# Pool-engine self-synchronisation around the ones-row memsets of the second-layer inner attention (`flip`), with a count of the top-k selections already issued

A Trainium2 kernel in raw Bass, reviewed for correctness before it was run.

## The reference

~~~python
import numpy as np
import jax
import jax.numpy as jnp
def _softmax(x, axis=-1):
    return jax.nn.softmax(x, axis=axis)
def _gelu(x):
    return jax.nn.gelu(x, approximate=True)
def _silu(x):
    return jax.nn.silu(x)
def _sigmoid(x):
    return jax.nn.sigmoid(x)
def _layernorm(x, axis=-1, eps=1e-05):
    m = jnp.mean(x, axis=axis, keepdims=True)
    v = jnp.var(x, axis=axis, keepdims=True)
    return (x - m) / jnp.sqrt(v + eps)
def _scatter_add(tgt, idx, src, axis=0):
    return tgt.at[idx].add(src)
def _segment_sum(src, seg, n):
    return jax.ops.segment_sum(src, seg, n)
kernel_name = 'mk_adaln_d2_jaxref_r4_12a803'
def setup_inputs(seed: int=0):
    np.random.seed(seed)
    _w = jnp.asarray
    def _L0_attn_setup():
        import math
        import jax, jax.numpy as jnp
        import numpy as np
        D_MODEL = 256
        NUM_HEADS = 16
        D_HEAD = D_MODEL // NUM_HEADS
        K_S = 32
        B, N = (2, 512)
        def _attn(x, Wq, bq, Wk, bk, Wv, bv, Wo, bo):
            b, n, _ = x.shape
            q = (x @ Wq.T + bq).reshape(b, n, NUM_HEADS, D_HEAD).transpose(0, 2, 1, 3)
            k = (x @ Wk.T + bk).reshape(b, n, NUM_HEADS, D_HEAD).transpose(0, 2, 1, 3)
            v = (x @ Wv.T + bv).reshape(b, n, NUM_HEADS, D_HEAD).transpose(0, 2, 1, 3)
            scores = jnp.einsum('bhqd,bhkd->bhqk', q, k) / math.sqrt(D_HEAD)
            causal = jnp.triu(jnp.ones((n, n), dtype=bool), k=1)
            neg_inf = jnp.array(-jnp.inf, dtype=scores.dtype)
            scores = jnp.where(causal, neg_inf, scores)
            vals, idx = jax.lax.top_k(scores, K_S)
            masked = jnp.full_like(scores, -jnp.inf)
            masked = jnp.put_along_axis(masked, idx, vals, axis=-1, inplace=False)
            attn = jax.nn.softmax(masked, axis=-1)
            out = jnp.einsum('bhqk,bhkd->bhqd', attn, v)
            out = out.transpose(0, 2, 1, 3).reshape(b, n, D_MODEL)
            y = out @ Wo.T + bo
            return (y, attn.mean(axis=1))
        def _reference_tuple_inner(x, Wq, bq, Wk, bk, Wv, bv, Wo, bo):
            return _attn(x, Wq, bq, Wk, bk, Wv, bv, Wo, bo)
        key = jax.random.key(seed)
        ks = jax.random.split(key, 9)
        s = 1.0 / math.sqrt(D_MODEL)
        return {'x': jax.random.normal(ks[0], (B, N, D_MODEL), dtype=jnp.float32), 'Wq': jax.random.normal(ks[1], (D_MODEL, D_MODEL), dtype=jnp.float32) * s, 'bq': jnp.zeros((D_MODEL,), dtype=jnp.float32), 'Wk': jax.random.normal(ks[2], (D_MODEL, D_MODEL), dtype=jnp.float32) * s, 'bk': jnp.zeros((D_MODEL,), dtype=jnp.float32), 'Wv': jax.random.normal(ks[3], (D_MODEL, D_MODEL), dtype=jnp.float32) * s, 'bv': jnp.zeros((D_MODEL,), dtype=jnp.float32), 'Wo': jax.random.normal(ks[4], (D_MODEL, D_MODEL), dtype=jnp.float32) * s, 'bo': jnp.zeros((D_MODEL,), dtype=jnp.float32)}
    _L0_attn_in = _L0_attn_setup()
    def _L0_ffn_setup():
        import jax, jax.numpy as jnp
        import numpy as np
        B, S, D, E = (4, 1024, 256, 8)
        key = jax.random.key(seed)
        k1, k2, k3, k4, k5 = jax.random.split(key, 5)
        scale = 1.0 / np.sqrt(D)
        return {'x': jax.random.normal(k1, (B, S, D), dtype=jnp.float32), 'Wg': jax.random.normal(k2, (D, D), dtype=jnp.float32) * scale, 'bg': jnp.zeros((D,), dtype=jnp.float32), 'We': jax.random.normal(k3, (E, D, D), dtype=jnp.float32) * scale, 'be': jnp.zeros((E, D), dtype=jnp.float32)}
    _L0_ffn_in = _L0_ffn_setup()
    _L0_c = _w((lambda *s: np.random.randn(*s).astype(np.float32) * 0.05)(4, 256))
    _L0_wmod = _w((lambda *s: np.random.randn(*s).astype(np.float32) * 0.05)(256, 6 * 256) * 256 ** (-0.5))
    def _L1_attn_setup():
        import jax, jax.numpy as jnp
        import numpy as np
        HIDDEN = 256
        NUM_HEADS = 16
        HEAD_SIZE = 64
        key = jax.random.key(seed)
        ks = jax.random.split(key, 5)
        B, S = (2, 512)
        scale = 1.0 / np.sqrt(HIDDEN)
        x = jax.random.normal(ks[0], (B, S, HIDDEN), dtype=jnp.float32)
        W_qkv = jax.random.normal(ks[1], (HIDDEN, 3 * NUM_HEADS * HEAD_SIZE), dtype=jnp.float32) * scale
        b_qkv = jnp.zeros((3 * NUM_HEADS * HEAD_SIZE,), dtype=jnp.float32)
        W_out = jax.random.normal(ks[2], (NUM_HEADS * HEAD_SIZE, HIDDEN), dtype=jnp.float32) * scale
        b_out = jnp.zeros((HIDDEN,), dtype=jnp.float32)
        return {'x': x, 'W_qkv': W_qkv, 'b_qkv': b_qkv, 'W_out': W_out, 'b_out': b_out}
    _L1_attn_in = _L1_attn_setup()
    def _L1_ffn_setup():
        import jax, jax.numpy as jnp
        import numpy as np
        B, T, C, H, E, K, F = (2, 512, 256, 16, 8, 2, 512)
        EPS = 1e-05
        def layernorm(x, w):
            m = x.mean(-1, keepdims=True)
            v = x.var(-1, keepdims=True)
            return (x - m) * jax.lax.rsqrt(v + EPS) * w
        def attention(x, c_attn_w, c_proj_w):
            b, t, c = x.shape
            hd = c // H
            q, k, v = jnp.split(x @ c_attn_w, 3, axis=-1)
            q = q.reshape(b, t, H, hd).transpose(0, 2, 1, 3)
            k = k.reshape(b, t, H, hd).transpose(0, 2, 1, 3)
            v = v.reshape(b, t, H, hd).transpose(0, 2, 1, 3)
            att = jnp.einsum('bhqd,bhkd->bhqk', q, k) / jnp.sqrt(jnp.asarray(hd, x.dtype))
            causal = jnp.tril(jnp.ones((t, t), bool))
            att = jnp.where(causal, att, jnp.asarray(-jnp.inf, att.dtype))
            att = jax.nn.softmax(att, axis=-1)
            y = jnp.einsum('bhqk,bhkd->bhqd', att, v)
            y = y.transpose(0, 2, 1, 3).reshape(b, t, c)
            return y @ c_proj_w
        def moe_mlp(x, router_w, w1, w2):
            b, t, c = x.shape
            xf = x.reshape(-1, c)
            router_logits = xf @ router_w
            probs = jax.nn.softmax(router_logits.astype(jnp.float32), axis=-1)
            rw, sel = jax.lax.top_k(probs, K)
            rw = rw / rw.sum(axis=-1, keepdims=True)
            rw = rw.astype(x.dtype)
            w1e = w1.reshape(c, E, F).transpose(1, 0, 2)
            w2e = w2.reshape(E, F, c)
            h = jax.nn.gelu(jnp.einsum('nc,ecf->enf', xf, w1e), approximate=False)
            y_all = jnp.einsum('enf,efc->nec', h, w2e)
            y_sel = jnp.take_along_axis(y_all, sel[:, :, None], axis=1)
            y = (y_sel * rw[:, :, None]).sum(axis=1)
            return y.reshape(b, t, c)
        key = jax.random.key(seed)
        ks = jax.random.split(key, 6)
        s = 0.02
        return {'x': jax.random.normal(ks[0], (B, T, C), jnp.float32), 'ln1_w': jnp.ones((C,), jnp.float32), 'c_attn_w': jax.random.normal(ks[1], (C, 3 * C), jnp.float32) * s, 'c_proj_w': jax.random.normal(ks[2], (C, C), jnp.float32) * s, 'ln2_w': jnp.ones((C,), jnp.float32), 'router_w': jax.random.normal(ks[3], (C, E), jnp.float32) * s, 'w1': jnp.clip(jax.random.normal(ks[4], (C, E * F), jnp.float32) * s, -0.06, 0.06), 'w2': jnp.clip(jax.random.normal(ks[5], (E * F, C), jnp.float32) * s, -0.06, 0.06)}
    _L1_ffn_in = _L1_ffn_setup()
    _L1_c = _w((lambda *s: np.random.randn(*s).astype(np.float32) * 0.05)(4, 256))
    _L1_wmod = _w((lambda *s: np.random.randn(*s).astype(np.float32) * 0.05)(256, 6 * 256) * 256 ** (-0.5))
    _d = {'L0_attn_x': _L0_attn_in['x'], 'L0_attn_Wq': _L0_attn_in['Wq'], 'L0_attn_bq': _L0_attn_in['bq'], 'L0_attn_Wk': _L0_attn_in['Wk'], 'L0_attn_bk': _L0_attn_in['bk'], 'L0_attn_Wv': _L0_attn_in['Wv'], 'L0_attn_bv': _L0_attn_in['bv'], 'L0_attn_Wo': _L0_attn_in['Wo'], 'L0_attn_bo': _L0_attn_in['bo'], 'L0_ffn_Wg': _L0_ffn_in['Wg'], 'L0_ffn_bg': _L0_ffn_in['bg'], 'L0_ffn_We': _L0_ffn_in['We'], 'L0_ffn_be': _L0_ffn_in['be'], 'L0_c': _L0_c, 'L0_wmod': _L0_wmod, 'L1_attn_W_qkv': _L1_attn_in['W_qkv'], 'L1_attn_b_qkv': _L1_attn_in['b_qkv'], 'L1_attn_W_out': _L1_attn_in['W_out'], 'L1_attn_b_out': _L1_attn_in['b_out'], 'L1_ffn_ln1_w': _L1_ffn_in['ln1_w'], 'L1_ffn_c_attn_w': _L1_ffn_in['c_attn_w'], 'L1_ffn_c_proj_w': _L1_ffn_in['c_proj_w'], 'L1_ffn_ln2_w': _L1_ffn_in['ln2_w'], 'L1_ffn_router_w': _L1_ffn_in['router_w'], 'L1_ffn_w1': _L1_ffn_in['w1'], 'L1_ffn_w2': _L1_ffn_in['w2'], 'L1_c': _L1_c, 'L1_wmod': _L1_wmod}
    _x0 = _d['L0_attn_x']
    _d['L0_attn_x'] = jax.random.normal(jax.random.fold_in(jax.random.key(seed), 1), (4, 1024, 256), dtype=_x0.dtype)
    del _x0
    return _d
def reference(L0_attn_x, L0_attn_Wq, L0_attn_bq, L0_attn_Wk, L0_attn_bk, L0_attn_Wv, L0_attn_bv, L0_attn_Wo, L0_attn_bo, L0_ffn_Wg, L0_ffn_bg, L0_ffn_We, L0_ffn_be, L0_c, L0_wmod, L1_attn_W_qkv, L1_attn_b_qkv, L1_attn_W_out, L1_attn_b_out, L1_ffn_ln1_w, L1_ffn_c_attn_w, L1_ffn_c_proj_w, L1_ffn_ln2_w, L1_ffn_router_w, L1_ffn_w1, L1_ffn_w2, L1_c, L1_wmod):
    def _L0_attn_ref(x, Wq, bq, Wk, bk, Wv, bv, Wo, bo):
        import math
        import jax, jax.numpy as jnp
        import numpy as np
        D_MODEL = 256
        NUM_HEADS = 16
        D_HEAD = D_MODEL // NUM_HEADS
        K_S = 32
        B, N = (2, 512)
        def _attn(x, Wq, bq, Wk, bk, Wv, bv, Wo, bo):
            b, n, _ = x.shape
            q = (x @ Wq.T + bq).reshape(b, n, NUM_HEADS, D_HEAD).transpose(0, 2, 1, 3)
            k = (x @ Wk.T + bk).reshape(b, n, NUM_HEADS, D_HEAD).transpose(0, 2, 1, 3)
            v = (x @ Wv.T + bv).reshape(b, n, NUM_HEADS, D_HEAD).transpose(0, 2, 1, 3)
            scores = jnp.einsum('bhqd,bhkd->bhqk', q, k) / math.sqrt(D_HEAD)
            causal = jnp.triu(jnp.ones((n, n), dtype=bool), k=1)
            neg_inf = jnp.array(-jnp.inf, dtype=scores.dtype)
            scores = jnp.where(causal, neg_inf, scores)
            vals, idx = jax.lax.top_k(scores, K_S)
            masked = jnp.full_like(scores, -jnp.inf)
            masked = jnp.put_along_axis(masked, idx, vals, axis=-1, inplace=False)
            attn = jax.nn.softmax(masked, axis=-1)
            out = jnp.einsum('bhqk,bhkd->bhqd', attn, v)
            out = out.transpose(0, 2, 1, 3).reshape(b, n, D_MODEL)
            y = out @ Wo.T + bo
            return (y, attn.mean(axis=1))
        def _reference_tuple_inner(x, Wq, bq, Wk, bk, Wv, bv, Wo, bo):
            return _attn(x, Wq, bq, Wk, bk, Wv, bv, Wo, bo)
        return _reference_tuple_inner(x, Wq, bq, Wk, bk, Wv, bv, Wo, bo)[0]
    def _L0_ffn_ref(x, Wg, bg, We, be):
        import jax, jax.numpy as jnp
        import numpy as np
        B, S, D, E = (4, 1024, 256, 8)
        probs = jax.nn.softmax(x @ Wg + bg, axis=-1)
        idx = jnp.argmax(probs, axis=-1)
        p = jnp.take_along_axis(probs, idx[..., None], axis=-1)[..., 0]
        e_idx = idx % We.shape[0]
        h = jax.nn.relu(jnp.einsum('bsd,edf->besf', x, We) + be[None, :, None, :])
        onehot = jax.nn.one_hot(e_idx, We.shape[0], dtype=x.dtype)
        out = jnp.einsum('besf,bse->bsf', h, onehot) * p[..., None]
        return out
    def _L1_attn_ref(x, W_qkv, b_qkv, W_out, b_out):
        import jax, jax.numpy as jnp
        import numpy as np
        HIDDEN = 256
        NUM_HEADS = 16
        HEAD_SIZE = 64
        B, S, _ = x.shape
        qkv = x @ W_qkv + b_qkv
        qkv = qkv.reshape(B, S, 3 * NUM_HEADS, HEAD_SIZE)
        Q = qkv[:, :, :NUM_HEADS, :]
        K = qkv[:, :, NUM_HEADS:2 * NUM_HEADS, :]
        V = qkv[:, :, 2 * NUM_HEADS:, :]
        scores = jnp.einsum('bqhi,bkhi->bhqk', Q, K) / jnp.sqrt(jnp.float32(HEAD_SIZE))
        mask = jnp.triu(jnp.full((S, S), -10000.0, dtype=scores.dtype), k=1)
        scores = scores + mask
        probs = jax.nn.softmax(scores, axis=-1)
        vals = jnp.einsum('bkhi,bhqk->bqhi', V, probs)
        vals = vals.reshape(B, S, NUM_HEADS * HEAD_SIZE)
        return vals @ W_out + b_out
    def _L1_ffn_ref(x, ln1_w, c_attn_w, c_proj_w, ln2_w, router_w, w1, w2):
        import jax, jax.numpy as jnp
        import numpy as np
        B, T, C, H, E, K, F = (2, 512, 256, 16, 8, 2, 512)
        EPS = 1e-05
        def layernorm(x, w):
            m = x.mean(-1, keepdims=True)
            v = x.var(-1, keepdims=True)
            return (x - m) * jax.lax.rsqrt(v + EPS) * w
        def attention(x, c_attn_w, c_proj_w):
            b, t, c = x.shape
            hd = c // H
            q, k, v = jnp.split(x @ c_attn_w, 3, axis=-1)
            q = q.reshape(b, t, H, hd).transpose(0, 2, 1, 3)
            k = k.reshape(b, t, H, hd).transpose(0, 2, 1, 3)
            v = v.reshape(b, t, H, hd).transpose(0, 2, 1, 3)
            att = jnp.einsum('bhqd,bhkd->bhqk', q, k) / jnp.sqrt(jnp.asarray(hd, x.dtype))
            causal = jnp.tril(jnp.ones((t, t), bool))
            att = jnp.where(causal, att, jnp.asarray(-jnp.inf, att.dtype))
            att = jax.nn.softmax(att, axis=-1)
            y = jnp.einsum('bhqk,bhkd->bhqd', att, v)
            y = y.transpose(0, 2, 1, 3).reshape(b, t, c)
            return y @ c_proj_w
        def moe_mlp(x, router_w, w1, w2):
            b, t, c = x.shape
            xf = x.reshape(-1, c)
            router_logits = xf @ router_w
            probs = jax.nn.softmax(router_logits.astype(jnp.float32), axis=-1)
            rw, sel = jax.lax.top_k(probs, K)
            rw = rw / rw.sum(axis=-1, keepdims=True)
            rw = rw.astype(x.dtype)
            w1e = w1.reshape(c, E, F).transpose(1, 0, 2)
            w2e = w2.reshape(E, F, c)
            h = jax.nn.gelu(jnp.einsum('nc,ecf->enf', xf, w1e), approximate=False)
            y_all = jnp.einsum('enf,efc->nec', h, w2e)
            y_sel = jnp.take_along_axis(y_all, sel[:, :, None], axis=1)
            y = (y_sel * rw[:, :, None]).sum(axis=1)
            return y.reshape(b, t, c)
        x = x + attention(layernorm(x, ln1_w), c_attn_w, c_proj_w)
        x = x + moe_mlp(layernorm(x, ln2_w), router_w, w1, w2)
        return x
    x = L0_attn_x
    mod = (_silu(L0_c) @ L0_wmod).reshape(L0_c.shape[0], 6, 1, -1)
    sa, ca, ga, sb, cb, gb = (mod[:, 0], mod[:, 1], mod[:, 2], mod[:, 3], mod[:, 4], mod[:, 5])
    ga = (2 * (ga >= 0) - 1) * jnp.maximum(jnp.abs(ga), 0.25)
    gb = (2 * (gb >= 0) - 1) * jnp.maximum(jnp.abs(gb), 0.25)
    h = _layernorm(x, axis=-1) * (1 + ca) + sa
    x = x + ga * _L0_attn_ref(h, L0_attn_Wq, L0_attn_bq, L0_attn_Wk, L0_attn_bk, L0_attn_Wv, L0_attn_bv, L0_attn_Wo, L0_attn_bo)
    h = _layernorm(x, axis=-1) * (1 + cb) + sb
    x = x + gb * _L0_ffn_ref(h, L0_ffn_Wg, L0_ffn_bg, L0_ffn_We, L0_ffn_be)
    mod = (_silu(L1_c) @ L1_wmod).reshape(L1_c.shape[0], 6, 1, -1)
    sa, ca, ga, sb, cb, gb = (mod[:, 0], mod[:, 1], mod[:, 2], mod[:, 3], mod[:, 4], mod[:, 5])
    ga = (2 * (ga >= 0) - 1) * jnp.maximum(jnp.abs(ga), 0.25)
    gb = (2 * (gb >= 0) - 1) * jnp.maximum(jnp.abs(gb), 0.25)
    h = _layernorm(x, axis=-1) * (1 + ca) + sa
    x = x + ga * _L1_attn_ref(h, L1_attn_W_qkv, L1_attn_b_qkv, L1_attn_W_out, L1_attn_b_out)
    h = _layernorm(x, axis=-1) * (1 + cb) + sb
    x = x + gb * _L1_ffn_ref(h, L1_ffn_ln1_w, L1_ffn_c_attn_w, L1_ffn_c_proj_w, L1_ffn_ln2_w, L1_ffn_router_w, L1_ffn_w1, L1_ffn_w2)
    return x
_drawn_inputs = setup_inputs
def setup_inputs(seed=0):
    import zlib
    import numpy as np
    out = dict(_drawn_inputs(seed))
    spreads = {'L0_attn_bq': (0.0, 0.642),
     'L0_attn_bk': (0.0, 0.8),
     'L0_attn_bv': (0.0, 0.296),
     'L0_attn_bo': (0.0, 0.297),
     'L0_ffn_bg': (0.0, 0.8),
     'L0_ffn_be': (0.0, 0.8),
     'L1_attn_b_qkv': (0.0, 0.1),
     'L1_attn_b_out': (0.0, 0.325),
     'L1_ffn_ln1_w': (1.0, 0.6),
     'L1_ffn_ln2_w': (1.0, 0.6)}
    factors = {'L0_ffn_Wg': 8.0,
     'L0_ffn_We': 8.0,
     'L1_ffn_c_attn_w': 8.0,
     'L1_ffn_c_proj_w': 8.0,
     'L1_ffn_router_w': 4.763,
     'L1_ffn_w1': 4.223,
     'L1_ffn_w2': 4.106}
    for name, (base, spread) in spreads.items():
        noise = np.random.default_rng([zlib.crc32(name.encode()), seed]).standard_normal(out[name].shape)
        drawn = base * np.exp(spread * noise) if base else spread * noise
        out[name] = jnp.asarray(drawn.astype(out[name].dtype))
    for name, factor in factors.items():
        out[name] = (out[name] * factor).astype(out[name].dtype)
    return out
~~~

## The kernel before

This version failed with a data race:

~~~text
RaceCondition: Serialization hazard (Pool instruction with Q7 core 6 writing SBUF partitions 96-111 then Pool instruction with Q7 core 0 writing SBUF partitions 96-111): the earlier instruction is Pool instruction #533 and engine Pool is only synchronized with Pool instructions through #531 when the current instruction issues; two Q7 cores both reading, or both writing, the same 16 SBUF partitions at the same time can corrupt data and hang the Pool engine (seen on trn2 hardware). Make the Pool engine wait for the earlier instruction's completion before it issues the current one.
Earlier instruction:
I-56142 :  PL TensorTensor wait:S[n4_var]>=2 out=[dt.float32@rstd_set+4:[[8, 128], [1, 4]]] in=[dt.float32@ve_set+4:[[8, 128], [1, 4]], dt.float32@mhalf_set:[[4, 128], [1, 4]]] op=AluOpType.pow  update:S[n4_rs]++1
Current instruction:
I-56144 :  PL Memset wait:S[a1_y]>=8 out=[dt.bfloat16@SC_set+4211200:[[43520, 2], [1, 4096]]] mode=Const constant=16256  update:S[a2_on]++1
~~~

Parts that the change does not touch are left out, as marked.

~~~python
from contextlib import ExitStack
import concourse.bass as bass
from concourse import mybir
F32 = mybir.dt.float32
BF16 = mybir.dt.bfloat16
U32 = mybir.dt.uint32
ALU = mybir.AluOpType
ACT = mybir.ActivationFunctionType
AX = mybir.AxisListType.X
P = 128
B = 4
N = 1024
D = 256
NT = N // P
KC = D // P
EPS = 1e-5
TOPK = 32
E = 8
F = 512
FC = F // P
NEG_REPLACED = -3.0e38
VC = 17
VW = 16 * VC + 16
TERMS = ((0, 0), (0, 1), (0, 2), (1, 0), (1, 1), (2, 0))
KROWS = 16 * len(TERMS)
RUNS = (((0, 3, 0, True), (48, 2, 1, True), (80, 1, 2, True)),
        ((0, 3, 0, False), (48, 2, 0, False), (80, 1, 0, False)))
class TopK:
    TILES = ((0, 7), (1, 6), (2, 5), (3, 4))
    STEPS = 64
    TICKS = 7 * 67 + 3
# ... lines 32 to 45 left out
TK = TopK()
class Wide:
    HG = 2
    GROUPS = 8
    UNITS = 16
    ORDER = (0, 2, 4, 6, 7, 5, 3, 1)
# ... lines 52 to 57 left out
WD = Wide()
class Flip:
    GROUPS = 4
    STEPS = 12
    UNITS = 4 * NT
    LATE = 20
# ... lines 64 to 82 left out
    def units_of(self, n):
        return range(4 * n, min(4 * n + 4, self.UNITS)) if n < 8 else range(0)
FL = Flip()
class Pace:
    STAGES = (("wide", 8 * 17, 0.47), ("prep", 12, 0.03), ("flip", 8 + 48, 0.21), ("moe", 64, 0.29))
# ... lines 88 to 93 left out
PC = Pace()
# ... lines 95 to 114 left out
def build(nc, x, ct, wmod, wqkv, bqk, bv, wo, bo, ffn_wg, ffn_bg, ffn_we, ffn_be, ln_w, router_w, w1, w2, out):
    ctx = ExitStack()
    with ctx:
        def sb(name, shape, dt=F32):
            return ctx.enter_context(nc.sbuf_tensor(name, shape, dt))
        def ps(name, shape, dt=F32):
            return ctx.enter_context(nc.psum_tensor(name, shape, dt))
        def sem(name):
            return ctx.enter_context(nc.semaphore(name))
        mod_dram = nc.dram_tensor("mod_rows", (B, 2, 6, D), F32, kind="Internal").ap()
        parts0 = nc.dram_tensor("parts0", (2, 3, 4, 16, 4, N), BF16, kind="Internal").ap()
        parts2 = nc.dram_tensor("parts2", (2, 3, 4, 16, 4, N), BF16, kind="Internal").ap()
# ... lines 127 to 147 left out
        X = sb("X", [P, NT, D])
        Z = sb("Z", [P, NT, D])
# ... lines 150 to 188 left out
        SC = sb("SC", [P, 21760])
# ... lines 190 to 203 left out
        XL = cut(12288, 2048).rearrange("p (t d) -> p t d", d=D)
# ... lines 205 to 226 left out
        H = [cut(2048 * i, 2048).rearrange("p (f n) -> p f n", n=512) for i in range(2)]
# ... lines 228 to 250 left out
        dvt = sem("dvt")
        ln = {n: {k: sem(f"{n}_{k}") for k in ("var", "rs", "xn")} for n in ("n0", "n1", "n2", "n3", "n4", "n5")}
        pj = {a: {k: sem(f"pj{a}_{k}") for k in ("wn", "pn", "fn", "hn", "rn", "pj", "vn", "dr")} for a in (0, 2)}
        t0 = {k: sem(f"t0_{k}") for k in ("st0", "st1", "mx", "e", "th", "vw", "k", "p", "sd", "ri", "nm", "wo", "y", "x")}
        f0 = {k: sem(f"f0_{k}") for k in ("w", "lg", "le", "nm", "se", "g", "y", "yb", "yc", "x")}
        a1 = {k: sem(f"a1_{k}") for k in ("w", "bs", "pj", "eqk", "ev", "s", "mx", "e", "ri", "nm", "wo", "y", "x")}
        a2 = {k: sem(f"a2_{k}") for k in ("d0", "st1", "st2", "st3", "on", "sm", "mt", "mh", "mf", "md", "pv", "o", "sd", "ri", "bc",
                                          "wo", "y", "x")}
        m1 = {k: sem(f"m1_{k}") for k in ("w0", "w1", "lg", "df", "e1", "h", "ge", "y", "z")}
        N_WLD = 16 * 9
        N_CONST = 17
# ... lines 262 to 264 left out
        def _(pe):
# ... lines 266 to 287 left out
            def norm(n, b):
                for idx in range(4):
                    half, c = idx // 2, idx % 2
                    if c == 0:
                        pe.wait_ge(ln[n]["xn"], b * NT + 4 * half + 4)
                    r = bank((n, b, idx))
                    for t in range(4):
# ... lines 295 to 319 left out
            def topk(b):
                s = t0
                def scores(p, c):
                    dh, hh, _, _ = TK.step(p)
# ... lines 324 to 332 left out
                def turn(p, c):
                    if c == 0:
                        pe.wait_ge(s["p"], (b * 64 + p) * 2 + 2)
                    r = bank(("t", b, p, c))
                    for blk in range(4 * c, min(4 * c + 4, 9)):
                        mm = pe.transpose(r[:, blk % 4 * P:blk % 4 * P + P], pr0[:, p % 2, blk * P:blk * P + P],
                                          ident[:, :])
# ... lines 340 to 424 left out
            def wide(b, at):
                s = a1
                def scores(G, u):
# ... lines 428 to 432 left out
                    for lo in range(0, w, 512):
                        hi = min(lo + 512, w)
                        pe.matmul(p[:, lo:hi], qm[:, j, i * P:i * P + P], kT[:, lo:hi], start=True, stop=(hi < w))
                    pe.matmul(p[:, w - P:w], identm[:, :], tri[:, 1, :], start=False, stop=True).then_inc(s["s"], 1)
                def turn(G, u):
                    i, j = WD.unit(u)
                    pe.wait_ge(s["e"], G * 16 + u + 1)
                    for c in range(WD.chunks(u)):
                        r = bank(("w", G, u, c))
                        for kb in range(4 * c, min(4 * c + 4, i + 1)):
                            mm = pe.transpose(r[:, kb % 4 * P:kb % 4 * P + P], pr[:, u % 2, kb * P:kb * P + P],
                                              ident[:, :])
# ... lines 445 to 467 left out
                for g in range(8):
                    G = b * 8 + g
# ... lines 470 to 502 left out
            def flip(b, at):
                s = a2
                G = FL.GROUPS
                pe.wait_ge(pj[2]["vn"], b * 2 + 2)
                def scores_for_max(g, u):
# ... lines 508 to 513 left out
                    w = (i + 1) * P
                    sg = stage2[g % 3]
                    for lo in range(0, w, 512):
                        hi = min(lo + 512, w)
                        pe.matmul(pA[c % 2][:, lo:hi], sg[0:KROWS, 0, j, i * P:i * P + P],
                                  sg[0:KROWS, 1, j, lo:hi], start=True, stop=(hi < w))
                    pe.matmul(pA[c % 2][:, w - P:w], identm[:, :], tri[:, 0, :], start=False, stop=True)\
                      .then_inc(s["sm"], 1)
# ... lines 522 to 538 left out
                def scores_across(g, n, j):
                    half, kb, q0, w = FL.step(n)
                    if n == 0 and j == 0:
                        pe.wait_ge(s["md"], (b * G + g + 1) * 32)
                        pe.wait_ge(s["on"], b * 3 + min(g, 2) + 1)
                    r = bank(("x", b, g, n, j))
                    sg = stage2[g % 3]
                    diag = kb * P >= half * 512
                    mm = pe.matmul(r[:, 0:w], sg[0:98, 1, j, kb * P:kb * P + P],
                                   sg[0:98, 0, j, q0:q0 + w], start=True, stop=not diag)
                    if diag:
                        mm = pe.matmul(r[:, 0:P], identm[:, :], triT[:, :], start=False, stop=True)
# ... lines 551 to 635 left out
            for b in range(B):
                at = beside(topk(b + 1) if b + 1 < B else None)
                if b + 1 < B:
                    prelude(b + 1)
                pe.wait_ge(pj[0]["vn"], min(b + 2, B) * 2)
                if b:
                    pe.wait_ge(m1["z"], b * E * NT)
                pe.wait_ge(t0["nm"], b * 8 + 8)
                project(b, [oall0[:, g, :] for g in range(4)], 4, wo0, t0, False, at)
                norm("n1", b)
                ffn(b)
                norm("n2", b)
                wide(b, at)
                project(b, oall_w, 8, wo1, a1, True, at)
                norm("n4", b)
                at("prep", 8)
                project_narrow(2, b, "n4", at)
                at("prep", 11)
                flip(b, at)
                project(b, oall2, 4, wo2, a2, False, at)
                norm("n5", b)
                moe(b, at)
        @block.sync
        def _(sp):
# ... lines 660 to 688 left out
            def narrow_parts(a, b, at):
                s = pj[a]
                dram = parts0 if a == 0 else parts2
                for c in range(KC):
                    for part_no in range(3):
# ... lines 694 to 697 left out
                        for side in range(2):
                            q = 2 * c + side
                            src = lowp[:, q, :] if part_no == 2 else part[:, 2 * q + part_no, :]
                            if a == 2 and c == 0:
                                for t, term in enumerate(TERMS):
                                    if term[side] == part_no:
                                        sp.dma_start(stage2[0][16 * t:16 * t + 16, side, :, :], src[0:64])\
                                          .then_inc(a2["d0"], 16)
                                sp.dma_start(dram[side, part_no, 1].rearrange("d h n -> (d h) n"), src[64:128])\
                                  .then_inc(s["dr"], 16)
# ... lines 708 to 720 left out
            def topk(b):
                s = t0
                def stage(dh):
                    g, h0 = dh // 2, dh % 2 * 2
# ... lines 725 to 748 left out
            def wide(b, at):
                for g in range(8):
                    G = b * 8 + g
# ... lines 752 to 759 left out
            def flip(b, at):
                s = a2
                G = FL.GROUPS
                def maxima_rows(g):
                    sp.wait_ge(s["mf"], b * FL.slots + FL.at["turn", g] + 1)
                    sg = stage2[g % 3]
                    sp.dma_start(sg[96:97, 0, :, :], nmh[:, :]).then_inc(s["md"], 16)
                    sp.dma_start(sg[97:98, 0, :, :], nml[:, :]).then_inc(s["md"], 16)
                def sums_columns(g):
                    sp.wait_ge(s["o"], (b * G + g) * 2 + 2)
# ... lines 770 to 772 left out
                sp.wait_ge(pj[2]["dr"], (b + 1) * 192)
                sp.wait_ge(a2["d0"], (b + 1) * 192)
                sp.wait_ge(pj[2]["pj"], b * 2 + 2)
                for g in (1, 2):
# ... lines 777 to 814 left out
            batch_rows(0)
            sp.dma_start(wo0, wo[0]).then_inc(t0["wo"], 16)
            group_weights(0)
            narrow_parts(0, 0, lambda name, i: None)
            sp.wait_ge(ln["n0"]["xn"], NT)
            sp.wait_ge(pj[0]["pj"], 2)
            tokens(1)
            for _ in topk(0):
                pass
            for b in range(B):
# ... lines 825 to 836 left out
                sp.wait_ge(a1["y"], b * NT + NT)
                sp.dma_start(wo2, wo[2]).then_inc(a2["wo"], 16)
                at("prep", 8)
                narrow_parts(2, b, at)
                at("prep", 11)
                flip(b, at)
                first_experts(b)
                sp.wait_ge(a2["y"], b * NT + NT)
                if b + 2 < B:
                    tokens(b + 2)
                if b + 1 < B:
                    sp.dma_start(wo0, wo[0]).then_inc(t0["wo"], 16)
                    group_weights(0)
                moe(b, at)
# ... lines 851 to 854 left out
        def _(act):
# ... lines 856 to 896 left out
            def topk(b):
                s = t0
                def scores(p, c):
                    gp = b * 64 + p
# ... lines 901 to 912 left out
                def turned(p, c):
                    r = filled(("t", b, p, c))
                    n = min(4, 9 - 4 * c)
                    act.activation(prT0[:, p % 2, 4 * c:4 * c + n, :].rearrange("p a n -> p (a n)"), r[:, 0:n * P],
                                   ACT.Copy).then_inc(s_re, 1)
# ... lines 918 to 944 left out
            def wide(b, at):
# ... lines 946 to 964 left out
                def turned(G, u):
                    i, _ = WD.unit(u)
                    for c in range(WD.chunks(u)):
                        w = min(i + 1 - 4 * c, 4) * P
                        r = filled(("w", G, u, c))
                        act.activation(prT[:, u % 4, c * 512:c * 512 + w], r[:, 0:w], ACT.Copy).then_inc(s_re, 1)
                act.wait_ge(s_qz, b + 1)
                for g in range(8):
                    G = b * 8 + g
# ... lines 974 to 997 left out
            def flip(b, at):
                s = a2
                def rows_high(g):
                    c = FL.at["turn", g]
# ... lines 1002 to 1046 left out
            for b in range(B):
# ... lines 1048 to 1060 left out
                for t in range(NT):
                    at("prep", t)
                norm("n4", b, lnw[:, 0, :], None)
                at("prep", 8)
                project_narrow(2, b, at)
# ... lines 1066 to 1070 left out
        def _(v):
# ... lines 1072 to 1109 left out
            def variance(n, h):
                ch.need(ch.n)
                v.tensor_scalar(ve[:, 4 * h:4 * h + 4], mv[:, 4 * h:4 * h + 4, 1], EPS, None, ALU.add)\
                 .then_inc(ln[n]["var"], 1)
            def normal(n, b, src, h):
                v.wait_ge(ln[n]["rs"], b * 2 + h + 1)
                for t in range(4 * h, 4 * h + 4):
                    v.tensor_scalar(xn[:, t, :], src[:, t, :], mv[:, t, 0:1], rstd[:, t:t + 1],
                                    ALU.subtract, ALU.mult).then_inc(ln[n]["xn"], 1)
            def norm(n, b, src):
                for h in range(2):
# ... lines 1121 to 1173 left out
            def topk(b):
                s = t0
                def maxima(p, n):
                    gp = b * 64 + p
# ... lines 1178 to 1285 left out
                    v.wait_ge(f0["yc"], b * 2 * NT + 2 * t + 2)
                    n = ch.mark(v.tensor_tensor(acc[2], acc[0], acc[1], ALU.add))
                    v.wait_ge(f0["yb"], b * NT + t + 1)
                    ch.need(n)
                    n = ch.mark(v.tensor_tensor(acc[3], acc[2], pV[:, 0:D], ALU.add))
                    ch.need(n)
                    n = ch.mark(v.scalar_tensor_tensor(out=tmp[0], in0=acc[3], scalar=0.0, in1=bc[:, 1, :],
                                                       op0=ALU.max, op1=ALU.mult))
                    ch.need(n)
                    m = v.tensor_tensor(X[:, t, :], X[:, t, :], tmp[0], ALU.add)
                    m.then_inc(f0["x"], 1)
                norm_end("n2", f0["x"], b, X)
            def wide(b, at):
                s = a1
                def rowmax(G, u):
                    w = (WD.unit(u)[0] + 1) * P
                    v.wait_ge(s["s"], G * 16 + u + 1)
                    if G * 16 + u >= 4:
                        v.wait_ge(s["e"], G * 16 + u - 3)
                    v.tensor_reduce(nmax[:, u % 4:u % 4 + 1], pA[(u + 1) % 2][:, 0:w], AX, ALU.max,
                                    negate=True).then_inc(s["mx"], 1)
                def inverse(G):
                    v.wait_ge(s["e"], G * 16 + 16)
                    v.reciprocal(rinv[:, G % 2, :], rsum[:, G % 2, :]).then_inc(s["ri"], 1)
                for g in range(8):
                    G = b * 8 + g
                    if g:
                        inverse(G - 1)
                    v.wait_ge(s["w"], (G + 1) * 48)
                    v.wait_ge(s["pj"], G * 3 + 3)
                    v.tensor_tensor(vs[:, :, :], pA[0][:, :].rearrange("p (t n) -> p t n", n=P),
                                    bv_bc[:, :].unsqueeze(1).to_broadcast([P, NT, P]), ALU.add).then_inc(s["ev"], 1)
                    at("wide", g * 17)
                    rowmax(G, 0)
                    rowmax(G, 1)
                    for u in range(16):
                        if u + 2 < 16:
                            rowmax(G, u + 2)
                        at("wide", g * 17 + 1 + u)
                inverse(b * 8 + 7)
            def flip(b, at):
                s = a2
                G = FL.GROUPS
                def row_max(g, u):
                    i, j = u // 4, u % 4
                    c = FL.at["max", g, u]
                    v.wait_ge(s["sm"], (b * G + g) * FL.UNITS + u + 1)
                    v.tensor_reduce(nmx[:, j, i:i + 1], pA[c % 2][:, 0:(i + 1) * P], AX, ALU.max, negate=True)\
                     .then_inc(s["mf"], 1)
                def rows_low(g):
                    c = FL.at["turn", g]
                    v.wait_ge(s["mh"], b * G + g + 1)
                    if b or g:
                        v.wait_ge(s["md"], (b * G + g) * 32)
                    v.tensor_tensor(nml[:, :], pA[c % 2][0:32, 0:P], nmh[:, :], ALU.subtract).then_inc(s["mf"], 1)
                def inverse(g):
                    v.wait_ge(s["sd"], (b * G + g + 1) * 64)
                    rows = slice(32 * g, 32 * g + 32)
                    v.reciprocal(rinv2[rows, :], rsb2[rows, :]).then_inc(s["ri"], 1)
                def normalise(g):
                    c = FL.at["sum", g]
                    v.wait_ge(s["bc"], b * G + g + 1)
                    v.wait_ge(s["o"], (b * G + g) * 2 + 2)
                    v.tensor_tensor(oall2[g], oall2[g], pA[c % 2][:, :], ALU.mult).then_inc(s["mf"], 1)
                for u in range(FL.UNITS):
                    row_max(0, u)
                    if u % 4 == 3:
                        at("flip", u // 4)
                rows_low(0)
                for g in range(G):
                    for n in range(FL.STEPS):
                        for u in FL.units_of(n):
                            if u == FL.LATE and g:
                                inverse(g - 1)
                                normalise(g - 1)
                            if g + 1 < G:
                                row_max(g + 1, u)
                        if n == 8 and g + 1 < G:
                            rows_low(g + 1)
                        at("flip", 8 + 12 * g + n)
                inverse(G - 1)
                normalise(G - 1)
            def moe(b, at):
                v.wait_ge(m1["lg"], b + 1)
                n = ch.mark(v.tensor_copy(gate2[:, :, :], pV[:, 0:NT * E].rearrange("p (t e) -> p t e", e=E)))
                ch.need(n)
                for t in range(NT):
                    n = ch.mark(v.max(v8[:, t, :], gate2[:, t, :]))
                ch.need(n)
                v.tensor_tensor(gsm[:, :, 0], v8[:, :, 1], v8[:, :, 0], ALU.subtract).then_inc(m1["df"], 1)
                for t in range(NT):
                    n = ch.mark(v.max_index(ix8[:, t, :], v8[:, t, :], gate2[:, t, :]))
                ch.need(n)
                n = ch.mark(v.tensor_copy(ixf[:, :, :], ix8[:, :, 0:2]))
                v.wait_ge(m1["e1"], b + 1)
                n = ch.mark(v.tensor_scalar(gsm[:, :, 2], gsm[:, :, 1], 1.0, None, ALU.add))
                ch.need(n)
                n = ch.mark(v.reciprocal(gsm[:, :, 3], gsm[:, :, 2]))
                ch.need(n)
                n = ch.mark(v.tensor_tensor(gsm[:, :, 4], gsm[:, :, 1], gsm[:, :, 3], ALU.mult))
                for r, dst in ((0, gate), (1, gate2)):
                    n = ch.mark(v.tensor_tensor(dst[:, :, :], iota_bc, ixf[:, :, r:r + 1].to_broadcast([P, NT, E]),
                                                ALU.is_equal))
                ch.need(n)
                for r, dst in ((0, gate), (1, gate2)):
                    n = ch.mark(v.tensor_tensor(dst[:, :, :], dst[:, :, :],
                                                gsm[:, :, 3 + r:4 + r].to_broadcast([P, NT, E]), ALU.mult))
                ch.need(n)
                n = ch.mark(v.tensor_tensor(gate[:, :, :], gate[:, :, :], gate2[:, :, :], ALU.add))
                ch.need(n)
                for r in range(2 * E + 1):
                    for i in range(4):
                        if r:
                            e, t = (r - 1) // 2, (r - 1) % 2 * 4 + i
                            q = (b * E + e) * NT + t
                            v.wait_ge(m1["y"], q + 1)
                            if e:
                                v.wait_ge(m1["z"], q - NT + 1)
                            v.scalar_tensor_tensor(out=Z[:, t, :], in0=expert_y[q % 2], scalar=gate[:, t, e:e + 1],
                                                   in1=Z[:, t, :], op0=ALU.mult, op1=ALU.add).then_inc(m1["z"], 1)
                        if r < 2 * E:
                            at("moe", 4 * r + i)
                v.wait_ge(m1["z"], (b + 1) * E * NT)
                for t in range(NT):
                    n = ch.mark(v.tensor_tensor(Z[:, t, :], Z[:, t, :], bc[:, 5, :], ALU.mult))
                ch.need(n)
                for t in range(NT):
                    n = ch.mark(v.tensor_tensor(X[:, t, :], X[:, t, :], Z[:, t, :], ALU.add))
                ch.need(n)
                v.sem_inc(s_fin, 1)
                ch.restart()
            def prelude(b):
                v.wait_ge(s_xl, b * 16 + 16)
                norm("n0", b, XL)
                project_narrow(0, b, vall0, lambda name, i: None)
                ch.restart()
            iota_bc = iota8[:, :].unsqueeze(1).to_broadcast([P, NT, E])
            prelude(0)
            for _ in topk(0):
                pass
            for b in range(B):
                at = beside(topk(b + 1) if b + 1 < B else None)
                if b + 1 < B:
                    prelude(b + 1)
                v.wait_ge(s_x, b * 16 + 16)
                v.wait_ge(s_bc, (b + 1) * 96)
                project(b, t0, X, bo_bc[:, 0, :], bc[:, 0, :], "n1", False, at)
                ffn(b)
                ch.restart()
                wide(b, at)
                project(b, a1, X, bo_bc[:, 1, :], bc[:, 2, :], "n3", True, at)
                v.wait_ge(ln["n3"]["xn"], b * NT + NT)
                for t in range(NT):
                    n = ch.mark(v.tensor_tensor(Z[:, t, :], xn[:, t, :], bc[:, 4, :], ALU.mult))
                ch.need(n)
                for t in range(NT):
                    n = ch.mark(v.tensor_tensor(Z[:, t, :], Z[:, t, :], bc[:, 3, :], ALU.add))
                ch.need(n)
                norm("n4", b, Z)
                at("prep", 8)
                project_narrow(2, b, vall2, at)
                ch.restart()
                at("prep", 11)
                flip(b, at)
                project(b, a2, Z, None, None, "n5", False, at)
                moe(b, at)
        @block.gpsimd
        def _(pool):
            def emptied(key):
                pool.wait_ge(s_re, place[key] + 1)
            c = Chain(pool, s_const)
            c.mark(pool.memset(ident[:, :], 0.0))
            c.mark(pool.memset(identm[:, :], 0.0))
            c.mark(pool.memset(tri[:, :, :], 0.0))
            c.mark(pool.memset(triT[:, :], 0.0))
            c.mark(pool.memset(mhalf[:, :], -0.5))
            c.mark(pool.memset(fmr, 0.0))
            c.mark(pool.memset(ones2[:, :], 1.0))
            c.mark(pool.memset(vall0[:, :, :], 0.0))
            c.mark(pool.memset(rinv0[:, :], 0.0))
            c.mark(pool.memset(rinv2[:, :], 0.0))
            c.mark(pool.iota(iota8[:, :], pattern=[[1, E]], base=0, channel_multiplier=0,
                             allow_small_or_imprecise_dtypes=True))
            c.need(c.n)
            c.mark(pool.affine_select(out=ident[:, :], in_=ident[:, :], compare_op=ALU.not_equal, fill=1.0,
                                      base=0, pattern=[[-1, P]], channel_multiplier=1))
            c.mark(pool.affine_select(out=identm[:, :], in_=identm[:, :], compare_op=ALU.not_equal, fill=80.0,
                                      base=0, pattern=[[-1, P]], channel_multiplier=1))
            for m, value in ((0, -(2.0 ** 90)), (1, -125.0)):
                c.mark(pool.affine_select(out=tri[:, m, :], in_=tri[:, m, :], compare_op=ALU.is_ge, fill=value,
                                          base=0, pattern=[[-1, P]], channel_multiplier=1))
            c.mark(pool.affine_select(out=triT[:, :], in_=triT[:, :], compare_op=ALU.is_ge, fill=-(2.0 ** 90),
                                      base=0, pattern=[[1, P]], channel_multiplier=-1))
            c.mark(pool.memset(vall0[:, :, 0:16 * VC].rearrange("p t (h d) -> p t h d", d=VC)[:, :, :, 16], 1.0))
            assert c.n == N_CONST
            def norm(n, b):
                for h in range(2):
                    pool.wait_ge(ln[n]["var"], b * 2 + h + 1)
                    pool.tensor_tensor(rstd[:, 4 * h:4 * h + 4], ve[:, 4 * h:4 * h + 4], mhalf[:, 0:4], ALU.pow)\
                        .then_inc(ln[n]["rs"], 1)
            carried = [0]
            def carrier():
                pool.wait_ge(t0["vw"], carried[0])
                pool.tensor_tensor(pool_step[:, :], ones2[:, :], ones2[:, :], ALU.mult).then_inc(t0["vw"], 1)
                carried[0] += 1
            def topk(b):
                s = t0
                def select(p):
                    gp = b * 64 + p
                    pool.wait_ge(s["th"], gp * 2 + 2)
                    if gp:
                        pool.wait_ge(s["p"], gp * 2)
                    carrier()
                    for i, (lo, hi) in enumerate(TK.parts(p)):
                        pool.tensor_scalar(keep0[:, lo:hi], ssb0[:, p % 2, lo:hi],
                                           vals0[:, p % 2, i, TOPK - 1:TOPK], None, ALU.is_ge).then_inc(s["k"], 1)
                    for i, (lo, hi) in enumerate(TK.parts(p)):
                        pool.wait_ge(s["k"], gp * 2 + i + 1)
                        pool.wait_ge(s["e"], gp * 2 + i + 1)
                        pool.tensor_tensor(pr0[:, p % 2, lo:hi], keep0[:, lo:hi], pr0[:, p % 2, lo:hi],
                                           ALU.mult).then_inc(s["p"], 1)
                def normalise(g):
                    for half in range(2):
                        emptied(("b", b, g, half))
                        cols = slice(512 * half, 512 * half + 512)
                        pool.tensor_tensor(oall0[:, g, cols], oall0[:, g, cols], rbc0[:, :], ALU.mult)\
                            .then_inc(s["nm"], 1)
                for k in range(TK.TICKS):
                    p, r = divmod(k, 7)
                    if r == 0 and p >= 19 and (p - 19) % 16 == 0:
                        normalise((p - 19) // 16)
                    if r == 6 and 0 <= p - 1 < 64:
                        select(p - 1)
                    yield
            def wide(b, at):
                s = a1
                def normalise(G):
                    emptied(("r", G, 1))
                    pool.tensor_tensor(oall_w[G % 8], oall_w[G % 8], rbc, ALU.mult).then_inc(s["nm"], 1)
                for g in range(8):
                    at("wide", g * 17)
                    if g:
                        normalise(b * 8 + g - 1)
                    for u in range(16):
                        at("wide", g * 17 + 1 + u)
                normalise(b * 8 + 7)
            def flip(b, at):
                pool.wait_ge(a1["y"], b * NT + NT)
                pool.memset(stage2[0][96:98, 1, :, :], 1.0).then_inc(a2["on"], 1)
                pool.wait_ge(pj[2]["dr"], (b + 1) * 192)
                pool.wait_ge(a2["d0"], (b + 1) * 192)
                for sg in (1, 2):
                    pool.memset(stage2[sg][96:98, 1, :, :], 1.0).then_inc(a2["on"], 1)
                for i in range(8 + 12 * FL.GROUPS):
                    at("flip", i)
            norm("n0", 0)
            for _ in topk(0):
                pass
            for b in range(B):
                at = beside(topk(b + 1) if b + 1 < B else None)
                if b + 1 < B:
                    norm("n0", b + 1)
                norm("n1", b)
                pool.wait_ge(pj[0]["dr"], min(b + 2, B) * 192)
                pool.wait_ge(s_x, b * 16 + 16)
                pool.memset(qm, 0.0).then_inc(s_qz, 1)
                norm("n2", b)
                wide(b, at)
                for t in range(NT):
                    at("prep", t)
                norm("n3", b)
                norm("n4", b)
                for i in range(8, 12):
                    at("prep", i)
                flip(b, at)
                norm("n5", b)
                for i in range(64):
                    at("moe", i)
_INS = ["x", "ct", "wmod0", "wmod1", "wqkv0", "wqkv1", "wqkv2", "bqk0", "bqk1", "bv0", "bv1", "wo0", "wo1", "wo2",
        "bo0", "bo1", "ffn_wg", "ffn_bg", "ffn_we", "ffn_be", "ln_w", "router_w", "w1", "w2"]
def kernel(**inp):
    import numpy as np
    import concourse.bacc as _bacc
    from concourse.bass_utils import run_bass_kernel_spmd as _run
    def slots(w, slot):
        w = np.asarray(w)
        d = w.shape[-1] // 16
        w = w.reshape(w.shape[:-1] + (16, d))
        if d < slot:
            pad = np.zeros(w.shape[:-1] + (slot - d,), w.dtype)
            w = np.concatenate([w, pad], axis=-1)
        return w.reshape(w.shape[:-2] + (16 * slot // P, P))
    def group(wq, wk, wv, slot):
        ws = [slots(w, slot).reshape(KC, P, -1, P).transpose(2, 1, 0, 3) for w in (wq, wk, wv)]
        return np.ascontiguousarray(np.concatenate(ws, axis=3))
    def spread(w):
        w = np.asarray(w)
        return w.reshape(w.shape[:-1] + (4, 4, 16)).swapaxes(-1, -2).reshape(w.shape)
    def narrow(wq, wk, wv):
        wq, wk = spread(wq), spread(wk)
        w = np.concatenate([wq, wk, wv], axis=1)
        return np.ascontiguousarray(w.reshape(KC, P, 3 * D).transpose(1, 0, 2))
    def out_weights(w, slot):
        return np.ascontiguousarray(slots(np.asarray(w).T, slot).transpose(2, 1, 0))
    a = {k: np.asarray(v) for k, v in inp.items()}
    qkv = a["L1_attn_W_qkv"].reshape(D, 3, N)
    bqkv = a["L1_attn_b_qkv"].reshape(3, N)
    cat = a["L1_ffn_c_attn_w"].reshape(D, 3, D)
    arr = {
        "x": a["L0_attn_x"],
        "ct": np.ascontiguousarray(np.stack([a["L0_c"], a["L1_c"]]).reshape(2, B, KC, P).transpose(3, 0, 2, 1)),
        "wmod0": a["L0_wmod"], "wmod1": a["L1_wmod"],
        "wqkv0": narrow(a["L0_attn_Wq"].T, a["L0_attn_Wk"].T, a["L0_attn_Wv"].T),
        "wqkv1": group(qkv[:, 0], qkv[:, 1], qkv[:, 2], 64),
        "wqkv2": narrow(cat[:, 0], cat[:, 1], cat[:, 2]),
        "bqk0": np.ascontiguousarray(spread(np.stack([a["L0_attn_bq"], a["L0_attn_bk"]])).reshape(2, KC, P)
                                     .transpose(2, 0, 1)),
        "bqk1": np.ascontiguousarray(np.stack([slots(bqkv[0], 64), slots(bqkv[1], 64)], axis=2)),
        "bv0": a["L0_attn_bv"],
        "bv1": np.ascontiguousarray(slots(bqkv[2], 64)),
        "wo0": out_weights(a["L0_attn_Wo"].T, 32),
        "wo1": out_weights(a["L1_attn_W_out"], 64),
        "wo2": out_weights(a["L1_ffn_c_proj_w"], 32),
        "bo0": a["L0_attn_bo"], "bo1": a["L1_attn_b_out"],
        "ffn_wg": a["L0_ffn_Wg"], "ffn_bg": a["L0_ffn_bg"], "ffn_be": a["L0_ffn_be"],
        "ffn_we": np.ascontiguousarray(a["L0_ffn_We"].reshape(E, KC, P, D).transpose(2, 1, 0, 3)),
        "ln_w": np.ascontiguousarray(np.stack([a["L1_ffn_ln1_w"], a["L1_ffn_ln2_w"]]).reshape(2, KC, P)
                                     .transpose(2, 0, 1)),
        "router_w": a["L1_ffn_router_w"],
        "w1": np.ascontiguousarray(a["L1_ffn_w1"].reshape(KC, P, E, F).transpose(2, 1, 0, 3)),
        "w2": np.ascontiguousarray(a["L1_ffn_w2"].reshape(E, FC, P, D).transpose(0, 2, 1, 3)),
    }
    nc = _bacc.Bacc("TRN2", target_bir_lowering=False, num_devices=1)
    ap, arrays = {}, {}
    for name in _INS:
        arrays[f"in_{name}"] = np.ascontiguousarray(arr[name])
        ap[name] = nc.dram_tensor(f"in_{name}", arr[name].shape, F32, kind="ExternalInput").ap()
    out = nc.dram_tensor("out_0", (B, N, D), F32, kind="ExternalOutput").ap()
    build(nc, ap["x"], ap["ct"], [ap["wmod0"], ap["wmod1"]], [ap["wqkv0"], ap["wqkv1"], ap["wqkv2"]],
          [ap["bqk0"], ap["bqk1"]], [ap["bv0"], ap["bv1"]], [ap["wo0"], ap["wo1"], ap["wo2"]],
          [ap["bo0"], ap["bo1"]], ap["ffn_wg"], ap["ffn_bg"], ap["ffn_we"], ap["ffn_be"], ap["ln_w"],
          ap["router_w"], ap["w1"], ap["w2"], out)
    r = _run(nc, [arrays], core_ids=[0])
    return r.results[0]["out_0"]
~~~

## The change

The memsets that put ones in rows 96 and 97 of the three `stage2` buffers start at partition 96, so a different Q7 core writes those partitions than in the full-width Pool instructions around them. The change makes Pool wait for its own earlier work before the first memset: the `n4` reciprocal roots, the `carrier` steps and the probability products of the interleaved `topk`. A Python-side counter, `chosen`, records how many selections of the next batch were issued, so the wait on `t0["p"]` can name an exact count. Each memset then waits for the one before it, and full-width Pool work resumes only after all three have completed.

~~~diff
--- before.py
+++ after.py
@@ -1482,9 +1482,9 @@
                 for h in range(2):
                     pool.wait_ge(ln[n]["var"], b * 2 + h + 1)
                     pool.tensor_tensor(rstd[:, 4 * h:4 * h + 4], ve[:, 4 * h:4 * h + 4], mhalf[:, 0:4], ALU.pow)\
                         .then_inc(ln[n]["rs"], 1)
-            carried = [0]
+            carried, chosen = [0], [0]
             def carrier():
                 pool.wait_ge(t0["vw"], carried[0])
                 pool.tensor_tensor(pool_step[:, :], ones2[:, :], ones2[:, :], ALU.mult).then_inc(t0["vw"], 1)
                 carried[0] += 1
@@ -1515,8 +1515,9 @@
                     if r == 0 and p >= 19 and (p - 19) % 16 == 0:
                         normalise((p - 19) // 16)
                     if r == 6 and 0 <= p - 1 < 64:
                         select(p - 1)
+                        chosen[0] = p
                     yield
             def wide(b, at):
                 s = a1
                 def normalise(G):
@@ -1530,20 +1531,26 @@
                         at("wide", g * 17 + 1 + u)
                 normalise(b * 8 + 7)
             def flip(b, at):
                 pool.wait_ge(a1["y"], b * NT + NT)
+                pool.wait_ge(ln["n4"]["rs"], b * 2 + 2)
+                pool.wait_ge(t0["vw"], carried[0])
+                pool.wait_ge(t0["p"], min((b + 1) * 128 + 2 * chosen[0], B * 128))
                 pool.memset(stage2[0][96:98, 1, :, :], 1.0).then_inc(a2["on"], 1)
                 pool.wait_ge(pj[2]["dr"], (b + 1) * 192)
                 pool.wait_ge(a2["d0"], (b + 1) * 192)
                 for sg in (1, 2):
+                    pool.wait_ge(a2["on"], b * 3 + sg)
                     pool.memset(stage2[sg][96:98, 1, :, :], 1.0).then_inc(a2["on"], 1)
+                pool.wait_ge(a2["on"], b * 3 + 3)
                 for i in range(8 + 12 * FL.GROUPS):
                     at("flip", i)
             norm("n0", 0)
             for _ in topk(0):
                 pass
             for b in range(B):
                 at = beside(topk(b + 1) if b + 1 < B else None)
+                chosen[0] = 0
                 if b + 1 < B:
                     norm("n0", b + 1)
                 norm("n1", b)
                 pool.wait_ge(pj[0]["dr"], min(b + 2, B) * 192)
~~~

## The check

The check is the build for the chip, then a run in the instruction-level simulator with its race detector on. The run must end, and the outputs must be finite and agree with the reference within bounds. The ways it can end:

A. it passes
B. a data race: two accesses to the same memory (SBUF, PSUM or DRAM) that nothing orders, a PSUM bank conflict among them
C. a semaphore race: a wait that different increments can meet, or an increment or clear that is not ordered with a wait and can change what the wait sees
D. deadlock or hang: instructions wait on each other for ever, whether the build finds the cycle, the simulator stops, or the run times out
E. NaN or inf turns up in an output or on the way
F. wrong values: finite, but they differ from the reference by more than the check allows
G. a read of memory that was never written or still holds another tile's data, or an access out of bounds
H. the build refuses the kernel: no space, an operand or instruction that the hardware rules do not allow, or a check of the builder such as low-precision accumulation
I. the chip stops the program with an error

## The review, before the run

**Order before the first memset (highest risk).** The reported pair was the second `n4` power, Pool #533, and the memset. The ids I-56142 and I-56144 leave room only for the memset's own wait between them. So at b=0 the `at("prep", 8..11)` calls put no Pool instruction after `norm("n4", b)`. The same pace applies for b=1 and 2, and b=3 has no `topk` beside it.

The last Pool instruction before `flip` is therefore the one that raises `n4_rs` to `b * 2 + 2`. `pool.wait_ge(ln["n4"]["rs"], b * 2 + 2)` waits for it. The detector speaks of synchronisation "through #531", a prefix, so everything earlier is covered too. That includes `normalise` in `wide` and in `topk`, whose `nm` semaphores get no wait here.

If a select did come last, `t0["p"]` covers it. Only a `normalise` of `topk` issued after both the last select and `n4` would escape, and the ids exclude that.

**Count of `t0["p"]`.** Each select adds two, matching the existing `gp * 2` waits. `topk(0)` leaves 128. Beside batch b, `gp = (b + 1) * 64 + p`, so after `chosen` selects the value is `(b + 1) * 128 + 2 * chosen`. `chosen[0] = p` follows `select(p - 1)`, so it equals the number issued. It is reset after `beside` is created, and tick 0 selects nothing. For b=3 the target is 512, which is `B * 128`. The target is always exactly what Pool has issued, so it is reachable and unambiguous.

**Count of `t0["vw"]`.** In the code shown only `carrier` increments it, once per `carried[0] += 1`. The wait names the full issued count.

**Count of `a2["on"]`.** There are three per batch. The waits are `3b+1`, `3b+2` and `3b+3`, each after that many memsets. PE still waits `b * 3 + min(g, 2) + 1`, which is at most `3b+3`.

**Order after the memsets.** `pool.wait_ge(a2["on"], b * 3 + 3)` stands before the `at("flip", i)` loop. Full-width selects cannot meet core 0 on partitions 96–111. The remaining Pool operands visible in the loop appear as full `[:, ...]` or whole tiles. The startup memsets already ran in the failing version.

**Deadlock.** The new waits name only increments from Pool instructions already issued in program order. The waits on `dr` and `d0` are unchanged: 12 DMAs of 16 each make 192 per batch. Pool blocks a little earlier but on nothing new, so no cycle appears.

**Data in `stage2`.** The staged terms fill rows 0–95, the maxima rows are side 0 of 96–97, and the ones are side 1. These are disjoint. Group 3 reuses `stage2[0]`, whose ones remain. Moving the memset later cannot hurt its readers, because PE waits on `on`.

**Least trusted place.** The memsets of `stage2[1]` and `stage2[2]` wait for `dr` and `d0`. The sync engine also waits for `pj[2]["pj"]` before it stages the same two buffers. All of them are cut from `SC`. If side 1 of either overlays something the narrow projection still reads, and `dr` does not imply `pj` through the evacuations, a read/write race on partitions 96–97 would appear. The layout lines are left out, and the earlier run stopped before these memsets. The change does not alter this order.

**Also unproven.** The rest of `flip`, `moe` and later batches lie beyond the earlier stop. The visible waits there are consistent: `md` is 32 per group, `z` is `E * NT` per batch, and `sd` is 64 per group.

**Numerics, shapes and space.** Nothing changes. No operand or allocation is added.

The PSUM/SBUF skill pages do not bear on the fix. The GPSIMD Engine Reference does: consecutive Pool instructions are no barrier between Q7 cores, and a wait on the completion semaphore is the remedy, which is what was added.

Chances: A 70%, B 15%, C 3%, D 3%, E 1%, F 5%, G 1%, H 1%, I 1%.

Forecast: A.

## The result

The version failed with a data race.

~~~text
RaceCondition: Single-core race (core 0)
WRITE(SC) without proper synchronization with prior op READ(SC) which is PE instruction #4518, but this WRITE is only synchronized with PE instructions through #4503.
Prior Instruction I-6088 :  PE Matmult out=[dt.float32@pA1_set+768:[[1024, 128], [1, 256]]] in=[dt.float32@SC_set+10752:[[21760, 128], [1, 256]], dt.float32@hT_set+896:[[2048, 128], [1, 128]]] start_tensor_calc=True stop_tensor_calc=False tile_size=(128, 128) tile_position=(0, 0) 
Current Instruction I-56153 :  PL Memset wait:S[a2_on]>=2 out=[dt.bfloat16@SC_set+4198400:[[43520, 2], [1, 4096]]] mode=Const constant=16256  update:S[a2_on]++1
~~~

## The repair

A later version passed the same check. Against the failing version:

~~~diff
--- before.py
+++ after.py
@@ -1532,18 +1532,19 @@
                 normalise(b * 8 + 7)
             def flip(b, at):
                 pool.wait_ge(a1["y"], b * NT + NT)
                 pool.wait_ge(ln["n4"]["rs"], b * 2 + 2)
                 pool.wait_ge(t0["vw"], carried[0])
                 pool.wait_ge(t0["p"], min((b + 1) * 128 + 2 * chosen[0], B * 128))
                 pool.memset(stage2[0][96:98, 1, :, :], 1.0).then_inc(a2["on"], 1)
                 pool.wait_ge(pj[2]["dr"], (b + 1) * 192)
                 pool.wait_ge(a2["d0"], (b + 1) * 192)
+                pool.wait_ge(pj[2]["pj"], b * 2 + 2)
                 for sg in (1, 2):
                     pool.wait_ge(a2["on"], b * 3 + sg)
                     pool.memset(stage2[sg][96:98, 1, :, :], 1.0).then_inc(a2["on"], 1)
                 pool.wait_ge(a2["on"], b * 3 + 3)
                 for i in range(8 + 12 * FL.GROUPS):
                     at("flip", i)
             norm("n0", 0)
             for _ in topk(0):
                 pass
~~~

## Why

**The fault.** In Pool's `flip`, the memsets of `stage2[1]` and `stage2[2]` are guarded against other engines, beyond the earlier wait on `a1["y"]`, by two waits: `pool.wait_ge(pj[2]["dr"], (b + 1) * 192)` and `pool.wait_ge(a2["d0"], (b + 1) * 192)`. None of the three covers the PE's last reads of the memory that `stage2[2]` shares with other data in `SC`.

**Which memset.** The message shows `wait:S[a2_on]>=2`. The line `pool.wait_ge(a2["on"], b * 3 + sg)` gives 2 only for `b` = 0 and `sg` = 2, so this is the ones-row memset of `stage2[2]` in the first batch.

**The overlap.** The memset starts at bf16 element 4198400 with a row of 43520. Since 96 × 43520 = 4177920, it starts at element 20480 of partition 96, which is fp32 word 10240. Its 4096 bf16 elements cover words 10240 to 12287 of partitions 96 and 97. The matmul reads words 10752 to 11007 of all 128 partitions, which lies inside that range.

**The order.** The matmul writes 256 columns at `pA1` + 768 and takes 128 columns of `hT` at 896. That fits token tile 7 and the first of the two contraction chunks. Word 10752 is 512 past 10240, which is where the V weights of chunk 0 would sit if the `[P, KC, 3 * D]` array from `narrow` began at 10240.

If the value projection is 8 tiles × 2 chunks of consecutive matmuls, and this is #4518, then it runs from #4504 to #4519. The synchronised limit, #4503, is the instruction just before it. That identification is inferred from the numbers.

It also matches what `dr` and `d0` count. In `narrow_parts` the DMAs move the two `side`s of split parts, which a2's scores use as query and key. Their completion implies that the query and key projections are done. It says nothing about the value projection behind them. So the memset could issue while the PE was still reading.

**What the change did.** The missing wait was already missing before the change, but the earlier run stopped at the first memset. The added waits on `rs`, `vw`, `p` and `on` order Pool against Pool, and they carried the run past the earlier race. None of them orders Pool behind these matmuls.

**The repair.** The single line `pool.wait_ge(pj[2]["pj"], b * 2 + 2)` removes the race, and the later version passed. The sync engine already waits for the same value before its `for g in (1, 2):`, where it appears to stage these buffers (the loop body is left out). This is a real order between the PE's reads and Pool's write, so it is a cure and does not merely silence the check. It stands before the loop, so it covers `stage2[1]` as well.

**Not settled.** The evidence does not show which instructions raise `pj[2]["pj"]`. The layout lines are left out, so what `stage2[1]` shares with other data in `SC` is not shown; only the `sg` = 2 memset was reported.

## On a chip

Yes, it could do harm: the engines run in parallel with no order but semaphores (the Trainium skill, Trainium Architecture — The Big Picture), so the memset could put ones over two partitions of a matmul operand before the PE reads it, giving finite but wrong projections. Whether it happens in a given run depends, among other things, on whether the DMA completions behind `dr` and `d0` arrive before the last projection matmuls. No chip run is shown.

## The review in hindsight

The review named this cause and chose another letter. Its "Least trusted place" says that the sync engine also waits for `pj[2]["pj"]` before staging the same two buffers, and that a race on partitions 96–97 would appear if `dr` does not imply `pj`.

The step that went wrong is the weight given to that doubt. The sentences that follow it are true: "The layout lines are left out, and the earlier run stopped before these memsets. The change does not alter this order." But an unchanged order is no comfort when no run has yet tested it and the check covers the whole version.

The printed code gave strong evidence. In the sync engine's `flip`, `sp.wait_ge(pj[2]["pj"], b * 2 + 2)` follows the waits on `dr` and `d0`, so what appears to be another writer of these buffers waited for more than those two. `narrow_parts`, as far as it is printed, moves the two score sides, and its 2 × 3 × 2 DMAs of 16 make up the whole 192 of `dr`, so `dr` counts no transfer of the value projection. Pool waits on no `pj[2]` semaphore except `dr`. The exact overlap needed the layout, but these lines justified far more than 15% for B.

Its account of the new Pool waits fits the run, which got past the earlier race.

## What to carry to other kernels

When two engines write the same buffer, set their wait lists side by side; a wait that one has and the other lacks must be shown to be implied or unneeded, or else be added. A DMA completion count vouches for those DMAs and for what had to come before them, and not by itself for later work, so list the reads of the reused memory that come after it, such as a later projection. When a repair lets a run pass an earlier stop, treat every instruction beyond that stop as untested, even where the change leaves it alone.
